# A change to a kernel

A Trainium2 kernel in raw Bass. Each change is traced through the code before it is run; then its result is given, and at the end why.

## The inputs

From the reference program:

~~~python
kernel_name = 'mk_adj_resnorm_d1_adj_768_e9c01b'
_drawn_inputs = setup_inputs
def setup_inputs(seed: int = 0):
    np.random.seed(seed)
    _w = jnp.asarray
    def _rec_inputs():
        import jax
        import jax.numpy as jnp
        _gk = jax.random.key(seed)
        x = -0.0001538 + 1 * jax.random.normal(jax.random.fold_in(_gk, 1), (128, 128, 768), jnp.float32)
        _a = jax.random.bernoulli(jax.random.fold_in(_gk, 2), 0.0625, (128, 128, 128))
        _af = _a.astype(jnp.float32)
        _af = _af * jax.random.uniform(jax.random.fold_in(_gk, 3), (128, 128, 128), jnp.float32, 0.05, 0.999992)
        adj = _af
        return x, adj
    x, adj = _rec_inputs()
    def _L0_gnn_setup():
        import jax, jax.numpy as jnp
        import numpy as np
        B, N, D, H = (8, 1024, 768, 12)
        HD = D // H
        def _split_heads(x):
            b, n, _ = x.shape
            return x.reshape(b, n, H, HD).transpose(0, 2, 1, 3)
        key = jax.random.key(seed)
        ks = jax.random.split(key, 10)
        input_graph = jax.random.normal(ks[0], (B, N, D), dtype=jnp.float32)
        u = jax.random.uniform(ks[1], (B, N, N), dtype=jnp.float32)
        keep = jax.random.uniform(ks[2], (B, N, N)) < 0.15
        adj = jnp.where(keep, u, 0.0)
        s = 1.0 / np.sqrt(D)
        Wq = jax.random.normal(ks[3], (D, D), dtype=jnp.float32) * s
        bq = jnp.zeros((D,), dtype=jnp.float32)
        Wk = jax.random.normal(ks[4], (D, D), dtype=jnp.float32) * s
        bk = jnp.zeros((D,), dtype=jnp.float32)
        Wv = jax.random.normal(ks[5], (D, D), dtype=jnp.float32) * s
        bv = jnp.zeros((D,), dtype=jnp.float32)
        beta = jnp.asarray(0.1, dtype=jnp.float32)
        return {'input_graph': input_graph, 'adj': adj, 'Wq': Wq, 'bq': bq, 'Wk': Wk, 'bk': bk, 'Wv': Wv, 'bv': bv, 'beta': beta}
    _L0_gnn_all = _L0_gnn_setup()
    _L0_gnn_in = {k: v for k, v in _L0_gnn_all.items() if k in ('Wq', 'bq', 'Wk', 'bk', 'Wv', 'bv', 'beta', )}
    del _L0_gnn_all
    return {
        "x": x,
        "adj": adj,
        "L0_gnn_Wq": _L0_gnn_in["Wq"],
        "L0_gnn_bq": _L0_gnn_in["bq"],
        "L0_gnn_Wk": _L0_gnn_in["Wk"],
        "L0_gnn_bk": _L0_gnn_in["bk"],
        "L0_gnn_Wv": _L0_gnn_in["Wv"],
        "L0_gnn_bv": _L0_gnn_in["bv"],
        "L0_gnn_beta": _L0_gnn_in["beta"],
    }
def setup_inputs(seed=0):
    import zlib
    import numpy as np
    out = dict(_drawn_inputs(seed))
    spreads = {'L0_gnn_bq': (0.0, 0.1), 'L0_gnn_bk': (0.0, 0.1), 'L0_gnn_bv': (0.0, 0.1)}
    factors = {}
    for name, (base, spread) in spreads.items():
        noise = np.random.default_rng([zlib.crc32(name.encode()), seed]).standard_normal(out[name].shape)
        drawn = base * np.exp(spread * noise) if base else spread * noise
        out[name] = jnp.asarray(drawn.astype(out[name].dtype))
    for name, factor in factors.items():
        out[name] = (out[name] * factor).astype(out[name].dtype)
    return out
~~~

## The kernel

This version passes the check below. Lines that stand in the diff are not repeated here, as marked.

~~~python
from contextlib import ExitStack
import concourse.bass as bass
from concourse import mybir
F32 = mybir.dt.float32
F32R = mybir.dt.float32r
ACT = mybir.ActivationFunctionType
ALU = mybir.AluOpType
AX = mybir.AxisListType
EPS = 1e-5
MASKED = -9000000000000000.0
def resnorm_attention(nc, x, adj, Wq, bq, Wk, bk, Wv, bv, beta, out):
    B, N, D = x.shape
    P = 128
    assert N == P and D % P == 0
    HD = 64
    HEADS = D // HD
    C = D // P
    PAIRS = HEADS // 2
    GB = 4
    GROUPS = B // GB
# ... lines 21 to 31 stand in the diff
    out_g = out.rearrange("(n g) r d -> n r g d", g=GB)
    adj_g = adj.rearrange("(n g) r k -> n r g k", g=GB)
    ctx = ExitStack()
    with ctx:
        def sb(name, shape, dt=F32):
            return ctx.enter_context(nc.sbuf_tensor(name, shape, dt))
        def sem(name):
            return ctx.enter_context(nc.semaphore(name))
        w_hi = sb("w_hi", [P, C, 3 * D], F32R)
        w_lo = sb("w_lo", [P, C, 3 * D], F32R)
        x_in = sb("x_in", [P, GB, D])
        xT_hi = sb("xT_hi", [P, C, ROWS], F32R)
        xT_lo = sb("xT_lo", [P, C, ROWS], F32R)
        y = sb("y", [P, GB, D])
        v = sb("v", [P, GB, HEADS, 2, HD], F32R)
        q_hi = sb("q_hi", [P, ROWS], F32R)
        q_lo = sb("q_lo", [P, ROWS], F32R)
        k_hi = sb("k_hi", [P, GB, 2, N], F32R)
        k_lo = sb("k_lo", [P, GB, 2, N], F32R)
        probs = sb("probs", [P, 2 * GB, N])
        pT_hi = sb("pT_hi", [P, GB, N], F32R)
        pT_lo = sb("pT_lo", [P, GB, N], F32R)
        mask = sb("mask", [P, GB, N])
        closed = sb("closed", [P, 2, N])
        ident = sb("ident", [P, P])
        bv_all = sb("bv_all", [P, D])
        bq_col = sb("bq_col", [P, PAIRS])
        bk_col = sb("bk_col", [P, PAIRS])
        beta_col = sb("beta_col", [P, 1])
        negmax = sb("negmax", [P, 2 * GB])
        rowsum = sb("rowsum", [P, 2 * GB])
        rinv = sb("rinv", [P, 2 * GB])
        stats = sb("stats", [P, GB, 2, 6])
        moments = sb("moments", [P, GB, 2])
        std = sb("std", [P, GB])
        rstd = sb("rstd", [P, GB])
# ... lines 68 to 77 stand in the diff
        small_loaded = sem("small_loaded")
        x_loaded = sem("x_loaded")
        adj_loaded = sem("adj_loaded")
        ident_zeroed = sem("ident_zeroed")
        ident_ready = sem("ident_ready")
        k_zeroed = sem("k_zeroed")
        bq_scaled = sem("bq_scaled")
        mask_step = sem("mask_step")
# ... lines 86 to 91 stand in the diff
        negmax_ready = sem("negmax_ready")
        exp_ready = sem("exp_ready")
        rinv_ready = sem("rinv_ready")
        probs_ready = sem("probs_ready")
        pT_ready = sem("pT_ready")
        pT_rounded = sem("pT_rounded")
        pT_split = sem("pT_split")
        attn_ready = sem("attn_ready")
        y_half = sem("y_half")
        y_added = sem("y_added")
        y_filled = sem("y_filled")
        y_free = sem("y_free")
        stats_done = sem("stats_done")
        var_ready = sem("var_ready")
        std_ready = sem("std_ready")
        rstd_ready = sem("rstd_ready")
        normed = sem("normed")
        waits_passed = sem("waits_passed")
        pieces = [(w, c, at) for w, at in ((Wv, 2 * D), (Wq, 0), (Wk, D)) for c in range(C)]
        def tile_of(i, k):
            return i * TILES + (FIRST_TILES + k)
        def halves(i, hp, half):
            return i * HALVES + (2 * hp + half + 1)
        def wait_alone(engine, semaphore, value):
            engine.wait_ge(semaphore, value)
            engine.sem_inc(waits_passed, 1)
        block = ctx.enter_context(nc.Block())
        @block.sync
        def _(sp):
            def load_x(i):
                sp.dma_start(x_in[:, :, :], x_g[i]).then_inc(x_loaded, 16)
            def load_adj(i):
                sp.dma_start(mask[:, :, :], adj_g[i]).then_inc(adj_loaded, 16)
            def store_y(i):
                wait_alone(sp, normed, i + 1)
                sp.dma_start(out_g[i], y[:, :, :]).then_inc(y_free, 16)
            load_x(0)
            for n, (w, c, _at) in enumerate(pieces):
                if n >= GB:
                    sp.wait_ge(w_split, n - GB + 1)
                sp.dma_start(y[:, n % GB, :], w[c * P:(c + 1) * P, :]).then_inc(w_loaded[n % GB], 16)
# ... lines 133 to 139 stand in the diff
                load_adj(i + 1)
                store_y(i)
            store_y(GROUPS - 1)
            sp.wait_ge(y_free, 16 * (GROUPS + 1))
        @block.gpsimd
        def _(pool):
            def make_mask(i):
                wait_alone(pool, adj_loaded, (i + 1) * 16)
                for r in range(GB // 2):
                    step = i * (3 * GB // 2) + 3 * r
                    part = mask[:, 2 * r:2 * r + 2, :]
                    pool.tensor_scalar(closed[:, :, :], part, 0.0, MASKED, ALU.is_le, ALU.mult).then_inc(mask_step, 1)
                    wait_alone(pool, mask_step, step + 1)
                    pool.tensor_scalar(part, part, beta_col[:, 0:1], None, ALU.mult).then_inc(mask_step, 1)
                    pool.wait_ge(mask_step, step + 2)
                    done = pool.tensor_tensor(part, part, closed[:, :, :], ALU.add)
                    done.then_inc(mask_step, 1)
                    wait_alone(pool, mask_step, step + 3)
                pool.sem_inc(mask_ready, 1)
            def fill_y(i):
                pool.wait_ge(y_free, i * 16 + 16)
                pool.wait_ge(x_loaded, i * 16 + 16)
                for g in range(GB):
                    done = pool.tensor_tensor(y[:, g, :], x_in[:, g, :], bv_all[:, :], ALU.add)
                done.then_inc(y_filled, 1)
            def normalise_probs(i, hp):
                for half in range(2):
                    pool.wait_ge(rinv_ready, halves(i, hp, half))
                    part = probs[:, half * GB:(half + 1) * GB, :]
                    scale = rinv[:, half * GB:(half + 1) * GB].unsqueeze(2).broadcast_to([P, GB, N])
                    pool.tensor_tensor(part, part, scale, ALU.mult).then_inc(probs_ready, 1)
            def group(i, last):
                normalise_probs(i, 0)
                fill_y(i)
                for hp in range(1, PAIRS):
                    normalise_probs(i, hp)
                if not last:
                    make_mask(i + 1)
            pool.dma_start(bv_all[:, :], bv.unsqueeze(0).broadcast_to([P, D])).then_inc(small_loaded, 16)
            pool.dma_start(beta_col[:, :], beta.unsqueeze(0).broadcast_to([P, 1])).then_inc(small_loaded, 16)
            pool.dma_start(bq_col[:, :], bq.rearrange("(n p) -> p n", p=P),
                           allow_slow_non_contiguous=True).then_inc(small_loaded, 16)
            pool.dma_start(bk_col[:, :], bk.rearrange("(n p) -> p n", p=P),
                           allow_slow_non_contiguous=True).then_inc(small_loaded, 16)
            pool.memset(ident[:, :], 0.0).then_inc(ident_zeroed, 1)
            pool.wait_ge(ident_zeroed, 1)
            pool.affine_select(out=ident[:, :], in_=ident[:, :], compare_op=ALU.not_equal, fill=1.0, base=0,
                               pattern=[[-1, P]], channel_multiplier=1).then_inc(ident_ready, 1)
            pool.memset(eps[:, :], EPS)
            pool.memset(k_hi[:, :, :, :].bitcast(F32), 0.0)
            pool.memset(k_lo[:, :, :, :].bitcast(F32), 0.0).then_inc(k_zeroed, 1)
            pool.wait_ge(small_loaded, 64)
            make_mask(0)
            with pool.Fori(0, GROUPS - 1) as i:
                group(i, False)
# ... lines 195 to 205 stand in the diff
                    pe.matmul(bank[:, :], hi, xT_lo[:, c, :], start=False, stop=False)
                    done = pe.matmul(bank[:, :], w_lo[:, c, at:at + P], xT_hi[:, c, :],
                                     start=False, stop=c == C - 1)
                if n == C:
# ... lines 210 to 217 stand in the diff
                    pe.matmul(bank[:, :VH], xT_hi[:, c, rows], w_hi[:, c, cols], start=c == 0, stop=False)
                    pe.matmul(bank[:, :VH], xT_hi[:, c, rows], w_lo[:, c, cols], start=False, stop=False)
# ... lines 220 to 231 stand in the diff
                pe.wait_ge(proj_lo, tile_of(i, Q_AT[hp] + 1) + 1)
                for g in range(GB):
                    to = score_ps[g // 2][:, (g % 2) * 2 * N:(g % 2 + 1) * 2 * N]
                    rows = slice(g * N, (g + 1) * N)
                    pe.matmul(to, q_hi[:, rows], k_hi[:, g, :, :], start=True, stop=False)
                    pe.matmul(to, q_hi[:, rows], k_lo[:, g, :, :], start=False, stop=False)
# ... lines 238 to 257 stand in the diff
            def group(i, last):
                for hp in range(PAIRS):
                    k = Q_AT[hp]
# ... lines 261 to 309 stand in the diff
            group(GROUPS - 1, True)
        @block.scalar
        def _(act):
            def q_rounded(i, hp):
                t = tile_of(i, Q_AT[hp])
# ... lines 315 to 321 stand in the diff
                act.wait_ge(proj_ready, tile_of(i, k) + 1)
# ... lines 323 to 355 stand in the diff
            def group(i, last):
                for hp in range(PAIRS):
                    if hp == PAIRS // 2:
                        for g in range(GB):
                            v_rounded(i, V1_AT + g, g, 1)
                    if hp >= 2:
                        pT_hi_of(i, hp - 2, 0)
                    q_rounded(i, hp)
# ... lines 364 to 396 stand in the diff
                               scale=SCALE if at == 0 else 1.0).then_inc(w_rounded, 1)
# ... lines 398 to 404 stand in the diff
        @block.vector
        def _(dve):
# ... lines 407 to 453 stand in the diff
                dve.reciprocal(rinv[:, part], rowsum[:, part]).then_inc(rinv_ready, 1)
            def add_to_y(i, hp, half):
                if hp == 0 and half == 0:
# ... lines 457 to 463 stand in the diff
            def y_stats(i, half):
                dve.wait_ge(y_added, halves(i, PAIRS - 1, half))
                for g in (2 * half, 2 * half + 1):
                    for s in range(2):
                        done = dve.bn_stats(stats[:, g, s, :], y[:, g, s * (D // 2):(s + 1) * (D // 2)])
                done.then_inc(stats_done, 1)
            def layernorm(i):
                wait_alone(dve, stats_done, 2 * i + 2)
                for g in range(GB):
                    done = dve.bn_aggr(moments[:, g, :], stats[:, g, :, :].rearrange("p s k -> p (s k)"))
                done.then_inc(var_ready, 1)
                dve.wait_ge(std_ready, i + 1)
                dve.reciprocal(rstd[:, :], std[:, :]).then_inc(rstd_ready, 1)
                dve.wait_ge(rstd_ready, i + 1)
                for g in range(GB):
                    done = dve.tensor_scalar(y[:, g, :], y[:, g, :], moments[:, g, 0:1], rstd[:, g:g + 1],
                                             ALU.subtract, ALU.mult)
                done.then_inc(normed, 1)
            def group(i, last):
                for hp in range(PAIRS):
                    if hp == PAIRS // 2:
                        for g in range(GB):
                            v_split(i, V1_AT + g, g, 1)
# ... lines 487 to 497 stand in the diff
                    k_split(i, hp)
                    if hp >= 2:
# ... lines 500 to 544 stand in the diff
            for n, (_w, c, at) in enumerate(pieces):
                dve.wait_ge(w_rounded, n + 1)
                dve.scalar_tensor_tensor(w_lo[:, c, at:at + D], y[:, n % GB, :], SCALE if at == 0 else 1.0,
                                         w_hi[:, c, at:at + D].bitcast(F32), ALU.mult,
                                         ALU.subtract).then_inc(w_split, 1)
# ... lines 550 to 556 stand in the diff
_INS = ["x", "adj", "L0_gnn_Wq", "L0_gnn_bq", "L0_gnn_Wk", "L0_gnn_bk", "L0_gnn_Wv", "L0_gnn_bv", "L0_gnn_beta"]
def kernel(**inputs):
    import numpy as _np
    import concourse.bacc as _bacc
    from concourse import mybir as _mybir
    from concourse.bass_utils import run_bass_kernel_spmd as _run
    nc = _bacc.Bacc("TRN2", target_bir_lowering=False, num_devices=1)
    arrays, args = {}, []
    for name in _INS:
        a = _np.ascontiguousarray(inputs[name])
        if a.ndim == 0:
            a = a.reshape(1)
        arrays[f"in_{name}_dram"] = a
        args.append(nc.dram_tensor(f"in_{name}_dram", a.shape, _mybir.dt.from_np(a.dtype), kind="ExternalInput").ap())
    args.append(nc.dram_tensor("out_0_dram", inputs["x"].shape, _mybir.dt.from_np(_np.dtype("float32")),
                               kind="ExternalOutput").ap())
    resnorm_attention(nc, *args)
    r = _run(nc, [arrays], core_ids=[0])
    return r.results[0]["out_0_dram"]
~~~

## The check

Each version is built for the chip and then run in the instruction-level simulator with its race detector on. The run must end, and the outputs must be finite and agree with the reference within bounds. A version can fail by a data race, a semaphore race, a deadlock, NaN or inf, wrong values, a read of memory that it has not written, or a refusal by the build. The simulator fills memory that was never written with NaN and refuses most reads of bytes that still belong to an earlier tile. The race detector takes semaphore waits and drains, with what follows from them, as order. Queue order serves between TensorE's matmuls and transposes, except in the row-tile case below; on another engine it does not order a compute instruction's write after an earlier compute instruction's read, whatever the distance. It also counts as data races, when nothing orders them, two engines on one PSUM bank and 32-partition quadrant, reads included; two matmuls from different row tiles of one tiling mode into one bank and quadrant; and two Pool instructions in which different Q7 cores both read or both write the same 16 partitions, the cores being counted from each operand's start partition. A wait on an engine's compute instruction covers its earlier compute instructions. Most reads of SBUF or PSUM bytes last written under another tensor's name are refused, padding included.

## Change 1, to the kernel above

~~~diff
--- before.py
+++ after.py
@@ -21,11 +21,14 @@
     ROWS = GB * N
     VH = D // 2
     SCALE = HD ** -0.5
+    BANKS = 4
     Q_AT = [0, 2, 4, 4 + 2 + GB, 4 + 4 + GB, 4 + 6 + GB]
     V1_AT = 6
-    X_AT = 2 * PAIRS + GB
-    V0_AT = X_AT + 2 * GB
-    TILES = V0_AT + GB
+    NEXT_AT = 2 * PAIRS + GB
+    X_AT = [NEXT_AT, NEXT_AT + 2, NEXT_AT + 5, NEXT_AT + 8]
+    V0_AT = [NEXT_AT + 4, NEXT_AT + 7, NEXT_AT + 10, NEXT_AT + 11]
+    TILES = NEXT_AT + 3 * GB
+    assert TILES % BANKS == 0
     FIRST_TILES = 3 * GB
     HALVES = 2 * PAIRS
     x_g = x.rearrange("(n g) r d -> n r g d", g=GB)
@@ -68,10 +71,10 @@
         eps = sb("eps", [P, 1])
         def bank(name):
             return ctx.enter_context(nc.psum_tensor(name, [P, 512], F32))
-        proj_ps = [bank("proj_ps0"), bank("proj_ps1")]
+        proj_ps = [bank(f"proj_ps{n}") for n in range(BANKS)]
         score_ps = [bank("score_ps0"), bank("score_ps1")]
-        pT_ps = [bank("pT_ps0"), bank("pT_ps1")]
-        attn_ps = [bank("attn_ps0"), bank("attn_ps1")]
+        pT_ps = bank("pT_ps")
+        attn_ps = bank("attn_ps")
         w_loaded = [sem(f"w_loaded{s}") for s in range(GB)]
         w_rounded = sem("w_rounded")
         w_split = sem("w_split")
@@ -86,6 +89,7 @@
         mask_ready = sem("mask_ready")
         proj_ready = sem("proj_ready")
         proj_hi = sem("proj_hi")
+        k_first_hi = sem("k_first_hi")
         proj_lo = sem("proj_lo")
         scores_ready = sem("scores_ready")
         scores_masked = sem("scores_masked")
@@ -133,7 +137,7 @@
                 if n == 0:
                     load_adj(0)
             with sp.Fori(0, GROUPS - 1) as i:
-                wait_alone(sp, proj_ready, tile_of(i, V0_AT - TILES))
+                wait_alone(sp, proj_ready, tile_of(i, X_AT[-1] + 2 - TILES))
                 wait_alone(sp, y_filled, i + 1)
                 load_x(i + 1)
                 wait_alone(sp, scores_masked, halves(i, PAIRS - 1, 1))
@@ -195,11 +199,11 @@
             group(GROUPS - 1, True)
         @block.tensor
         def _(pe):
-            def project(i, k, at, first, n, m):
+            def project(i, k, at, n, m):
                 t = tile_of(i, k)
-                bank = proj_ps[k % 2]
+                bank = proj_ps[k % BANKS]
                 if m == 0:
-                    pe.wait_ge(proj_lo, t - 1)
+                    pe.wait_ge(proj_lo, t - BANKS + 1)
                 for c in range(m, n):
                     hi = w_hi[:, c, at:at + P]
                     pe.matmul(bank[:, :], hi, xT_hi[:, c, :], start=c == 0, stop=False)
@@ -210,8 +214,8 @@
                     done.then_inc(proj_ready, 1)
             def project_v(i, k, g, v_half):
                 t = tile_of(i, k)
-                bank = proj_ps[k % 2]
-                pe.wait_ge(proj_lo, t if k == V0_AT or k == V0_AT - TILES else t - 1)
+                bank = proj_ps[k % BANKS]
+                pe.wait_ge(proj_lo, t - BANKS + 1 if v_half else tile_of(i, X_AT[g] + 2))
                 cols = slice(2 * D + v_half * VH, 2 * D + (v_half + 1) * VH)
                 rows = slice(g * N, (g + 1) * N)
                 for c in range(C):
@@ -220,12 +224,13 @@
                     done = pe.matmul(bank[:, :VH], xT_lo[:, c, rows], w_hi[:, c, cols],
                                      start=False, stop=c == C - 1)
                 done.then_inc(proj_ready, 1)
-            def transpose_x(i, k, g, x_half, wait=True):
+            def transpose_x(i, g, x_half, wait=True):
+                k = X_AT[g] + x_half
                 if wait:
-                    pe.wait_ge(proj_lo, tile_of(i, k) - 1)
+                    pe.wait_ge(proj_lo, tile_of(i, k) - BANKS + 1)
                 for j in range(C // 2):
                     c = x_half * (C // 2) + j
-                    done = pe.transpose(proj_ps[k % 2][:, j * N:(j + 1) * N], x_in[:, g, c * P:(c + 1) * P],
+                    done = pe.transpose(proj_ps[k % BANKS][:, j * N:(j + 1) * N], x_in[:, g, c * P:(c + 1) * P],
                                         ident[:, :])
                 done.then_inc(proj_ready, 1)
             def scores(i, hp):
@@ -238,20 +243,18 @@
                     done = pe.matmul(to, q_lo[:, rows], k_hi[:, g, :, :], start=False, stop=True)
                     if g % 2 == 1:
                         done.then_inc(scores_ready, 1)
-            def transpose_probs(i, hp):
-                for half in range(2):
-                    pe.wait_ge(probs_ready, halves(i, hp, half))
-                    for j in range(GB):
-                        done = pe.transpose(pT_ps[half][:, j * N:(j + 1) * N], probs[:, half * GB + j, :],
-                                            ident[:, :])
-                    done.then_inc(pT_ready, 1)
+            def transpose_probs(i, hp, half):
+                pe.wait_ge(probs_ready, halves(i, hp, half))
+                for j in range(GB):
+                    done = pe.transpose(pT_ps[:, j * N:(j + 1) * N], probs[:, half * GB + j, :], ident[:, :])
+                done.then_inc(pT_ready, 1)
             def attend(i, hp, half):
                 pe.wait_ge(pT_split, halves(i, hp, half))
-                if hp > 0:
-                    pe.wait_ge(y_added, halves(i, hp - 1, half))
+                if hp > 0 or half > 0:
+                    pe.wait_ge(y_added, halves(i, hp, half) - 1)
                 for j in range(GB):
                     g, h = 2 * half + j // 2, 2 * hp + j % 2
-                    to = attn_ps[half][:, j * 2 * HD:(j + 1) * 2 * HD]
+                    to = attn_ps[:, j * 2 * HD:(j + 1) * 2 * HD]
                     pe.matmul(to, pT_hi[:, j, :], v[:, g, h, :, :], start=True, stop=False)
                     done = pe.matmul(to, pT_lo[:, j, :], v[:, g, h, :, :], start=False, stop=True)
                 done.then_inc(attn_ready, 1)
@@ -261,49 +264,62 @@
                     if hp == PAIRS // 2:
                         for g in range(GB):
                             project_v(i, V1_AT + g, g, 1)
-                    project(i, k, hp * P, True, C // 2, 0)
-                    if hp >= 2:
-                        transpose_probs(i, hp - 2)
-                    project(i, k, hp * P, True, C, C // 2)
+                    project(i, k, hp * P, C // 2, 0)
+                    if hp >= 2:
+                        transpose_probs(i, hp - 2, 0)
+                    project(i, k, hp * P, C, C // 2)
                     if hp >= 1:
                         scores(i, hp - 1)
                     if hp >= 2:
                         attend(i, hp - 2, 0)
-                    project(i, k + 1, D + hp * P, True, C, 0)
+                        transpose_probs(i, hp - 2, 1)
+                    project(i, k + 1, D + hp * P, C, 0)
                     if hp >= 2:
                         attend(i, hp - 2, 1)
                 if last:
-                    transpose_probs(i, PAIRS - 2)
+                    transpose_probs(i, PAIRS - 2, 0)
                     scores(i, PAIRS - 1)
                     attend(i, PAIRS - 2, 0)
+                    transpose_probs(i, PAIRS - 2, 1)
                     attend(i, PAIRS - 2, 1)
-                    transpose_probs(i, PAIRS - 1)
+                    transpose_probs(i, PAIRS - 1, 0)
                     attend(i, PAIRS - 1, 0)
+                    transpose_probs(i, PAIRS - 1, 1)
                     attend(i, PAIRS - 1, 1)
                     return
                 pe.wait_ge(x_loaded, i * 16 + 32)
-                between = [lambda: transpose_probs(i, PAIRS - 2), lambda: scores(i, PAIRS - 1),
-                           lambda: attend(i, PAIRS - 2, 0), lambda: attend(i, PAIRS - 2, 1)]
-                for g in range(GB):
-                    transpose_x(i, X_AT + 2 * g, g, 0)
-                    transpose_x(i, X_AT + 2 * g + 1, g, 1)
-                    between[g]()
-                project_v(i, V0_AT, 0, 0)
-                project_v(i, V0_AT + 1, 1, 0)
-                transpose_probs(i, PAIRS - 1)
-                project_v(i, V0_AT + 2, 2, 0)
+                transpose_x(i, 0, 0)
+                transpose_x(i, 0, 1)
+                transpose_probs(i, PAIRS - 2, 0)
+                transpose_x(i, 1, 0)
+                scores(i, PAIRS - 1)
+                transpose_x(i, 1, 1)
+                attend(i, PAIRS - 2, 0)
+                transpose_probs(i, PAIRS - 2, 1)
+                project_v(i, V0_AT[0], 0, 0)
+                transpose_x(i, 2, 0)
+                transpose_x(i, 2, 1)
+                attend(i, PAIRS - 2, 1)
+                project_v(i, V0_AT[1], 1, 0)
+                transpose_x(i, 3, 0)
+                transpose_x(i, 3, 1)
+                transpose_probs(i, PAIRS - 1, 0)
+                project_v(i, V0_AT[2], 2, 0)
                 attend(i, PAIRS - 1, 0)
-                project_v(i, V0_AT + 3, 3, 0)
+                transpose_probs(i, PAIRS - 1, 1)
+                project_v(i, V0_AT[3], 3, 0)
                 attend(i, PAIRS - 1, 1)
             pe.wait_ge(x_loaded, 16)
             pe.wait_ge(ident_ready, 1)
-            for g in range(GB):
+            for g in range(2):
                 for x_half in range(2):
-                    k = X_AT + 2 * g + x_half - TILES
-                    transpose_x(0, k, g, x_half, wait=g > 0)
+                    transpose_x(-1, g, x_half, wait=False)
             pe.wait_ge(w_split, C)
             for g in range(GB):
-                project_v(0, V0_AT + g - TILES, g, 0)
+                project_v(-1, V0_AT[g], g, 0)
+                if g + 2 < GB:
+                    transpose_x(-1, g + 2, 0)
+                    transpose_x(-1, g + 2, 1)
             pe.wait_ge(w_split, 3 * C)
             with pe.Fori(0, GROUPS - 1) as i:
                 group(i, False)
@@ -315,7 +331,7 @@
                 act.wait_ge(proj_ready, t + 1)
                 if hp > 0:
                     act.wait_ge(scores_ready, halves(i, hp - 1, 1))
-                act.activation(q_hi[:, :], proj_ps[Q_AT[hp] % 2][:, :], ACT.Identity,
+                act.activation(q_hi[:, :], proj_ps[Q_AT[hp] % BANKS][:, :], ACT.Identity,
                                bias=bq_col[:, hp:hp + 1]).then_inc(proj_hi, 1)
             def k_rounded(i, hp):
                 k = Q_AT[hp] + 1
@@ -323,33 +339,31 @@
                 for h in range(2):
                     part = slice(h * HD, (h + 1) * HD)
                     done = act.activation(k_hi[part, :, h, :],
-                                          proj_ps[k % 2][part, :].rearrange("p (g n) -> p g n", g=GB),
+                                          proj_ps[k % BANKS][part, :].rearrange("p (g n) -> p g n", g=GB),
                                           ACT.Identity, bias=bk_col[part, hp:hp + 1])
-                done.then_inc(proj_hi, 1)
+                    done.then_inc(proj_hi if h == 1 else k_first_hi, 1)
             def v_rounded(i, k, g, v_half):
                 act.wait_ge(proj_ready, tile_of(i, k) + 1)
                 heads = slice(v_half * HEADS // 2, (v_half + 1) * HEADS // 2)
-                act.activation(v[:, g, heads, 0, :], proj_ps[k % 2][:, :VH].rearrange("p (h d) -> p h d", d=HD),
+                act.activation(v[:, g, heads, 0, :], proj_ps[k % BANKS][:, :VH].rearrange("p (h d) -> p h d", d=HD),
                                ACT.Copy).then_inc(proj_hi, 1)
-            def x_rounded(i, k, g, x_half):
+            def x_rounded(i, g, x_half):
+                k = X_AT[g] + x_half
                 act.wait_ge(proj_ready, tile_of(i, k) + 1)
                 chunks = slice(x_half * C // 2, (x_half + 1) * C // 2)
                 act.activation(xT_hi[:, chunks, g * N:(g + 1) * N],
-                               proj_ps[k % 2][:, :C // 2 * N].rearrange("p (c n) -> p c n", n=N),
+                               proj_ps[k % BANKS][:, :C // 2 * N].rearrange("p (c n) -> p c n", n=N),
                                ACT.Copy).then_inc(proj_hi, 1)
             def pT_hi_of(i, hp, half):
                 act.wait_ge(pT_ready, halves(i, hp, half))
-                if half == 1:
-                    act.wait_ge(attn_ready, halves(i, hp, 0))
-                act.activation(pT_hi[:, :, :], pT_ps[half][:, :].rearrange("p (j n) -> p j n", n=N),
+                act.activation(pT_hi[:, :, :], pT_ps[:, :].rearrange("p (j n) -> p j n", n=N),
                                ACT.Copy).then_inc(pT_rounded, 1)
-            def exps(i, hp):
-                for half in range(2):
-                    act.wait_ge(negmax_ready, halves(i, hp, half))
-                    for j in range(half * GB, (half + 1) * GB):
-                        done = act.activation(probs[:, j, :], probs[:, j, :], ACT.Exp, bias=negmax[:, j:j + 1],
-                                              accum_out=rowsum[:, j:j + 1])
-                    done.then_inc(exp_ready, 1)
+            def exps(i, hp, half):
+                act.wait_ge(negmax_ready, halves(i, hp, half))
+                for j in range(half * GB, (half + 1) * GB):
+                    done = act.activation(probs[:, j, :], probs[:, j, :], ACT.Exp, bias=negmax[:, j:j + 1],
+                                          accum_out=rowsum[:, j:j + 1])
+                done.then_inc(exp_ready, 1)
             def stds(i):
                 act.wait_ge(var_ready, i + 1)
                 act.activation(std[:, :], moments[:, :, 1], ACT.Sqrt, bias=eps[:, 0:1]).then_inc(std_ready, 1)
@@ -364,33 +378,40 @@
                     if hp >= 2:
                         pT_hi_of(i, hp - 2, 1)
                     if hp >= 1:
-                        exps(i, hp - 1)
+                        exps(i, hp - 1, 0)
+                        exps(i, hp - 1, 1)
                     k_rounded(i, hp)
                 if last:
                     pT_hi_of(i, PAIRS - 2, 0)
                     pT_hi_of(i, PAIRS - 2, 1)
-                    exps(i, PAIRS - 1)
+                    exps(i, PAIRS - 1, 0)
+                    exps(i, PAIRS - 1, 1)
                     pT_hi_of(i, PAIRS - 1, 0)
                     pT_hi_of(i, PAIRS - 1, 1)
                     stds(i)
                     return
-                for g in range(GB):
-                    x_rounded(i, X_AT + 2 * g, g, 0)
-                    x_rounded(i, X_AT + 2 * g + 1, g, 1)
-                    if g == 0:
-                        pT_hi_of(i, PAIRS - 2, 0)
+                x_rounded(i, 0, 0)
+                x_rounded(i, 0, 1)
+                pT_hi_of(i, PAIRS - 2, 0)
+                x_rounded(i, 1, 0)
+                x_rounded(i, 1, 1)
+                exps(i, PAIRS - 1, 0)
                 pT_hi_of(i, PAIRS - 2, 1)
-                exps(i, PAIRS - 1)
-                v_rounded(i, V0_AT, 0, 0)
-                v_rounded(i, V0_AT + 1, 1, 0)
+                exps(i, PAIRS - 1, 1)
+                v_rounded(i, V0_AT[0], 0, 0)
+                x_rounded(i, 2, 0)
+                x_rounded(i, 2, 1)
+                v_rounded(i, V0_AT[1], 1, 0)
+                x_rounded(i, 3, 0)
+                x_rounded(i, 3, 1)
                 pT_hi_of(i, PAIRS - 1, 0)
-                v_rounded(i, V0_AT + 2, 2, 0)
+                v_rounded(i, V0_AT[2], 2, 0)
                 pT_hi_of(i, PAIRS - 1, 1)
-                v_rounded(i, V0_AT + 3, 3, 0)
+                v_rounded(i, V0_AT[3], 3, 0)
                 stds(i)
-            for g in range(GB):
+            for g in range(2):
                 for x_half in range(2):
-                    x_rounded(0, X_AT + 2 * g + x_half - TILES, g, x_half)
+                    x_rounded(-1, g, x_half)
             for n, (_w, c, at) in enumerate(pieces):
                 act.wait_ge(w_loaded[n % GB], 16 * (n // GB + 1))
                 act.activation(w_hi[:, c, at:at + D], y[:, n % GB, :], ACT.Copy,
@@ -398,7 +419,10 @@
             act.wait_ge(bq_scaled, 1)
             act.wait_ge(k_zeroed, 1)
             for g in range(GB):
-                v_rounded(0, V0_AT + g - TILES, g, 0)
+                v_rounded(-1, V0_AT[g], g, 0)
+                if g + 2 < GB:
+                    x_rounded(-1, g + 2, 0)
+                    x_rounded(-1, g + 2, 1)
             with act.Fori(0, GROUPS - 1) as i:
                 group(i, False)
             group(GROUPS - 1, True)
@@ -407,47 +431,50 @@
             def q_split(i, hp):
                 t = tile_of(i, Q_AT[hp])
                 dve.wait_ge(proj_hi, t + 1)
-                dve.scalar_tensor_tensor(q_lo[:, :], proj_ps[Q_AT[hp] % 2][:, :], bq_col[:, hp:hp + 1],
+                dve.scalar_tensor_tensor(q_lo[:, :], proj_ps[Q_AT[hp] % BANKS][:, :], bq_col[:, hp:hp + 1],
                                          q_hi[:, :].bitcast(F32), ALU.add, ALU.subtract).then_inc(proj_lo, 1)
             def k_split(i, hp):
                 k = Q_AT[hp] + 1
-                dve.wait_ge(proj_hi, tile_of(i, k) + 1)
                 for h in range(2):
+                    if h == 0:
+                        dve.wait_ge(k_first_hi, i * PAIRS + (hp + 1))
+                    else:
+                        dve.wait_ge(proj_hi, tile_of(i, k) + 1)
                     part = slice(h * HD, (h + 1) * HD)
                     done = dve.scalar_tensor_tensor(k_lo[part, :, h, :],
-                                                    proj_ps[k % 2][part, :].rearrange("p (g n) -> p g n", g=GB),
+                                                    proj_ps[k % BANKS][part, :].rearrange("p (g n) -> p g n", g=GB),
                                                     bk_col[part, hp:hp + 1], k_hi[part, :, h, :].bitcast(F32),
                                                     ALU.add, ALU.subtract)
                 done.then_inc(proj_lo, 1)
             def v_split(i, k, g, v_half):
                 dve.wait_ge(proj_hi, tile_of(i, k) + 1)
                 heads = slice(v_half * HEADS // 2, (v_half + 1) * HEADS // 2)
-                dve.tensor_tensor(v[:, g, heads, 1, :], proj_ps[k % 2][:, :VH].rearrange("p (h d) -> p h d", d=HD),
+                dve.tensor_tensor(v[:, g, heads, 1, :], proj_ps[k % BANKS][:, :VH].rearrange("p (h d) -> p h d", d=HD),
                                   v[:, g, heads, 0, :].bitcast(F32), ALU.subtract).then_inc(proj_lo, 1)
-            def x_split(i, k, g, x_half):
+            def x_split(i, g, x_half):
+                k = X_AT[g] + x_half
                 dve.wait_ge(proj_hi, tile_of(i, k) + 1)
                 chunks = slice(x_half * C // 2, (x_half + 1) * C // 2)
                 rows = slice(g * N, (g + 1) * N)
                 dve.tensor_tensor(xT_lo[:, chunks, rows],
-                                  proj_ps[k % 2][:, :C // 2 * N].rearrange("p (c n) -> p c n", n=N),
+                                  proj_ps[k % BANKS][:, :C // 2 * N].rearrange("p (c n) -> p c n", n=N),
                                   xT_hi[:, chunks, rows].bitcast(F32), ALU.subtract).then_inc(proj_lo, 1)
             def pT_lo_of(i, hp, half):
                 dve.wait_ge(pT_rounded, halves(i, hp, half))
-                dve.tensor_tensor(pT_lo[:, :, :], pT_ps[half][:, :].rearrange("p (j n) -> p j n", n=N),
+                dve.tensor_tensor(pT_lo[:, :, :], pT_ps[:, :].rearrange("p (j n) -> p j n", n=N),
                                   pT_hi[:, :, :].bitcast(F32), ALU.subtract).then_inc(pT_split, 1)
-            def mask_scores(i, hp):
-                if hp == 0:
+            def mask_scores(i, hp, half):
+                if hp == 0 and half == 0:
                     dve.wait_ge(mask_ready, i + 1)
-                for half in range(2):
-                    dve.wait_ge(scores_ready, halves(i, hp, half))
-                    part = probs[:, half * GB:(half + 1) * GB, :]
-                    of_graph = mask[:, 2 * half:2 * half + 2, :].unsqueeze(2).broadcast_to([P, 2, 2, N])
-                    dve.tensor_tensor(part.rearrange("p (g h) n -> p g h n", h=2),
-                                      score_ps[half][:, :].rearrange("p (g h n) -> p g h n", h=2, n=N),
-                                      of_graph, ALU.add).then_inc(scores_masked, 1)
-                    dve.wait_ge(scores_masked, halves(i, hp, half))
-                    dve.tensor_reduce(negmax[:, half * GB:(half + 1) * GB], part, AX.X, ALU.max,
-                                      negate=True).then_inc(negmax_ready, 1)
+                dve.wait_ge(scores_ready, halves(i, hp, half))
+                part = probs[:, half * GB:(half + 1) * GB, :]
+                of_graph = mask[:, 2 * half:2 * half + 2, :].unsqueeze(2).broadcast_to([P, 2, 2, N])
+                dve.tensor_tensor(part.rearrange("p (g h) n -> p g h n", h=2),
+                                  score_ps[half][:, :].rearrange("p (g h n) -> p g h n", h=2, n=N),
+                                  of_graph, ALU.add).then_inc(scores_masked, 1)
+                dve.wait_ge(scores_masked, halves(i, hp, half))
+                dve.tensor_reduce(negmax[:, half * GB:(half + 1) * GB], part, AX.X, ALU.max,
+                                  negate=True).then_inc(negmax_ready, 1)
             def invert_sums(i, hp, half):
                 dve.wait_ge(exp_ready, halves(i, hp, half))
                 part = slice(half * GB, (half + 1) * GB)
@@ -457,7 +484,7 @@
                     dve.wait_ge(y_filled, i + 1)
                 dve.wait_ge(attn_ready, halves(i, hp, half))
                 to = y[:, 2 * half:2 * half + 2, hp * P:(hp + 1) * P].rearrange("p g (h d) -> p g h d", h=2)
-                parts = attn_ps[half][:, :].rearrange("p (g h s d) -> p s g h d", g=2, h=2, s=2)
+                parts = attn_ps[:, :].rearrange("p (g h s d) -> p s g h d", g=2, h=2, s=2)
                 dve.tensor_tensor(to, parts[:, 0], to, ALU.add).then_inc(y_half, 1)
                 dve.wait_ge(y_half, halves(i, hp, half))
                 dve.tensor_tensor(to, parts[:, 1], to, ALU.add).then_inc(y_added, 1)
@@ -487,11 +514,12 @@
                     if hp >= 2:
                         pT_lo_of(i, hp - 2, 0)
                     if hp >= 1:
-                        mask_scores(i, hp - 1)
+                        mask_scores(i, hp - 1, 0)
+                        mask_scores(i, hp - 1, 1)
                     q_split(i, hp)
                     if hp >= 2:
+                        add_to_y(i, hp - 2, 0)
                         pT_lo_of(i, hp - 2, 1)
-                        add_to_y(i, hp - 2, 0)
                     if hp >= 1:
                         invert_sums(i, hp - 1, 0)
                         invert_sums(i, hp - 1, 1)
@@ -500,45 +528,51 @@
                         add_to_y(i, hp - 2, 1)
                 if last:
                     pT_lo_of(i, PAIRS - 2, 0)
-                    mask_scores(i, PAIRS - 1)
+                    mask_scores(i, PAIRS - 1, 0)
+                    mask_scores(i, PAIRS - 1, 1)
+                    add_to_y(i, PAIRS - 2, 0)
                     pT_lo_of(i, PAIRS - 2, 1)
-                    add_to_y(i, PAIRS - 2, 0)
                     add_to_y(i, PAIRS - 2, 1)
                     invert_sums(i, PAIRS - 1, 0)
                     invert_sums(i, PAIRS - 1, 1)
                     pT_lo_of(i, PAIRS - 1, 0)
+                    add_to_y(i, PAIRS - 1, 0)
                     pT_lo_of(i, PAIRS - 1, 1)
-                    add_to_y(i, PAIRS - 1, 0)
                     y_stats(i, 0)
                     add_to_y(i, PAIRS - 1, 1)
                     y_stats(i, 1)
                     layernorm(i)
                     return
-                for g in range(GB):
-                    x_split(i, X_AT + 2 * g, g, 0)
-                    x_split(i, X_AT + 2 * g + 1, g, 1)
-                    if g == 0:
-                        pT_lo_of(i, PAIRS - 2, 0)
+                pT_lo_of(i, PAIRS - 2, 0)
+                x_split(i, 0, 0)
+                x_split(i, 0, 1)
+                mask_scores(i, PAIRS - 1, 0)
+                x_split(i, 1, 0)
+                mask_scores(i, PAIRS - 1, 1)
+                x_split(i, 1, 1)
+                add_to_y(i, PAIRS - 2, 0)
                 pT_lo_of(i, PAIRS - 2, 1)
-                mask_scores(i, PAIRS - 1)
-                add_to_y(i, PAIRS - 2, 0)
+                invert_sums(i, PAIRS - 1, 0)
+                v_split(i, V0_AT[0], 0, 0)
+                invert_sums(i, PAIRS - 1, 1)
+                x_split(i, 2, 0)
+                x_split(i, 2, 1)
                 add_to_y(i, PAIRS - 2, 1)
-                v_split(i, V0_AT, 0, 0)
-                invert_sums(i, PAIRS - 1, 0)
-                invert_sums(i, PAIRS - 1, 1)
-                v_split(i, V0_AT + 1, 1, 0)
+                v_split(i, V0_AT[1], 1, 0)
+                x_split(i, 3, 0)
+                x_split(i, 3, 1)
                 pT_lo_of(i, PAIRS - 1, 0)
-                v_split(i, V0_AT + 2, 2, 0)
+                v_split(i, V0_AT[2], 2, 0)
+                add_to_y(i, PAIRS - 1, 0)
                 pT_lo_of(i, PAIRS - 1, 1)
-                add_to_y(i, PAIRS - 1, 0)
                 y_stats(i, 0)
-                v_split(i, V0_AT + 3, 3, 0)
+                v_split(i, V0_AT[3], 3, 0)
                 add_to_y(i, PAIRS - 1, 1)
                 y_stats(i, 1)
                 layernorm(i)
-            for g in range(GB):
+            for g in range(2):
                 for x_half in range(2):
-                    x_split(0, X_AT + 2 * g + x_half - TILES, g, x_half)
+                    x_split(-1, g, x_half)
             dve.wait_ge(small_loaded, 64)
             dve.tensor_scalar(bq_col[:, :], bq_col[:, :], SCALE, None, ALU.mult).then_inc(bq_scaled, 1)
             dve.wait_ge(bq_scaled, 1)
@@ -550,7 +584,10 @@
             dve.wait_ge(w_split, len(pieces))
             dve.sem_inc(y_free, 16)
             for g in range(GB):
-                v_split(0, V0_AT + g - TILES, g, 0)
+                v_split(-1, V0_AT[g], g, 0)
+                if g + 2 < GB:
+                    x_split(-1, g + 2, 0)
+                    x_split(-1, g + 2, 1)
             with dve.Fori(0, GROUPS - 1) as i:
                 group(i, False)
             group(GROUPS - 1, True)
~~~

### Trace

1. The hunks in order.
 - Constants: BANKS = 4; NEXT_AT = 16; X_AT = [16,18,21,24]; V0_AT = [20,23,26,27]; TILES = 28.
 - PSUM: four proj_ps banks, single `pT_ps` and `attn_ps`.
 - New semaphore `k_first_hi`.
 - Sync: the x_in reload waits on a different proj_ready value.
 - PE project, project_v and transpose_x: bank k % 4 and new proj_lo waits.
 - PE transpose_probs is now per half; attend has a new y_added wait.
 - PE group and prologue are reordered.
 - ACT: k_rounded increments per half, pT_hi_of loses its attn_ready wait, exps is per half, and the order is new.
 - DVE: k_split has two waits, mask_scores is per half, and add_to_y(…,0) precedes pT_lo_of(…,1). Tail and prologue are reordered.

2. PSUM space and tile numbering. Banks: 4 + 2 + 1 + 1 = 8, which fills PSUM exactly. Tile positions 16..27 are x0 x0 x1 x1 v0 x2 x2 v1 x3 x3 v2 v3, and the PE, ACT and DVE tails all follow that order. TILES % 4 = 0 and FIRST_TILES = 12, so tile number and k share a bank residue. With i = -1, k = 16 gives tile 0 and k = 27 gives tile 11.

3. Are proj banks released before reuse? Tile t needs tile t-4 split, which is proj_lo >= t-3.
 - The prologue's tiles 0..3 use fresh banks.
 - v0 is t = 4 and waits 2 (needs 1 for the bank, 2 for xT of graph 0).
 - v1 is t = 7 and waits tile_of(-1,20) = 4, against need 4 and 4.
 - v2 is t = 10 and waits 7, against need 7 and 7.
 - v3 is t = 11 and waits 10, against need 8 and 10.
 - The first project, t = 12, waits 9. It also reads xT_lo from tile 9, and v3's earlier wait for 10 on the same in-order PE queue covers that.
 - The middle group repeats these with 28 added.

4. x_in reload: at i = 0, `tile_of(i, X_AT[-1] + 2 - TILES)` = 10, so tile 9, the last x transpose, has finished. y_filled covers Pool's read of x_in. That wait is sufficient.

5. k_first_hi: ACT increments once per pair, and DVE waits i*6 + hp + 1. For h = 1 it waits proj_hi. The last hp of group 0 waits 6, the first of group 1 waits 7. Each half's operands start at partition 0 or 64, the same within one instruction.

6. Single pT_ps: can PE overwrite it while ACT or DVE still reads? The PE order is transpose_probs(hp-2,0), attend(hp-2,0), transpose_probs(hp-2,1), attend(hp-2,1). Every attend waits pT_split of its half, and pT_lo_of itself waited on pT_rounded. Both readers are therefore finished before the next transpose. The dropped attn_ready wait in pT_hi_of protected pT_hi. Now pT_ready for half 1 is incremented by a PE instruction after attend(…,0), and PE matmuls complete in order, so `act.wait_ge(pT_ready, halves(i, hp, half))` covers it.

7. Single attn_ps: attend waits `y_added` at halves - 1, the previous reader. For (0,0) there is no such wait, but pT_split(i,0,0) comes from a DVE instruction after the previous group's last add_to_y, so it is ordered.

8. probs is one buffer, `probs = sb("probs", [P, 2 * GB, N])`, rewritten per pair. Who orders the next pair's write of half 1 after this pair's use of it? Take group 0, hp = 2, with the PE order from the new group:
 - project(…, C // 2, 0)
 - transpose_probs(0, 0, 0)
 - the rest of project
 - scores(0, 1)
 - attend(0, 0, 0)
 - transpose_probs(0, 0, 1)

 DVE at hp = 2 runs pT_lo_of(0,0,0), mask_scores(0,1,0), mask_scores(0,1,1), q_split. The last mask call waits `dve.wait_ge(scores_ready, halves(i, hp, half))` = 0 + 2 + 1 + 1 = 4. PE raises scores_ready to 4 within scores(0,1), before attend(0,0,0) and before transpose_probs(0,0,1). DVE may then write probs[:, 4:8, :] through `dve.tensor_tensor(part…, score_ps[half]…)`.

9. Does another wait order that write after PE's read of probs[:, 4:8, :]? Before mask_scores(0,1,1), DVE waits pT_rounded 1, mask_ready (earlier), scores_ready 3 and 4, and scores_masked 3. pT_rounded 1 comes from ACT after pT_ready 1, which is the half 0 transpose. None reaches the half 1 transpose, whose pT_ready increment is number 2. In the other direction, transpose_probs(0,0,1) waits probs_ready 2, and PE has waited pT_split 1 in attend(0,0,0); that comes from pT_lo_of, before the mask write in the DVE queue. Neither side waits on the other, so PE's read and DVE's write of the same SBUF bytes are unordered.

10. Pool is a second party. normalise_probs(0,0) for half 1 does `pool.tensor_tensor(part, part, scale, ALU.mult).then_inc(probs_ready, 1)`, raising probs_ready to 2. In the old order, transpose_probs waited for both halves before scores(0,1), so scores_ready carried Pool's completion to DVE. In the new order PE waited only probs_ready 1 before scores(0,1). Could scores itself carry it? Its printed wait is only on proj_lo, a DVE semaphore. Pool's half 1 read and write are therefore also unordered with DVE's write for pair 1. Half 0 is safe: transpose_probs(…,0) still precedes scores.

11. Later trips: hp = 3, 4, 5 repeat the pattern. In the tail, scores(i,5) precedes transpose_probs(i,4,1), while DVE's mask_scores(i,5,1) comes before pT_lo_of(i,4,1). The last group does likewise. The values would also suffer: half 1 of pair hp-2 can be replaced by raw masked scores of pair hp-1 before being transposed.

12. Could a deadlock stop the run earlier? Prologue: PE's first four transposes need no bank wait. ACT and DVE round and split those, then process the weights, and only then serve v0. PE merely waits at t = 8 for proj_lo 5. At hp = 2, pT_lo_of(0,0,0) needs only transpose half 0, the masks need scores(0,1), add_to_y(0,0,0) needs attend(0,0,0), and pT_lo_of(0,0,1) needs the following transpose. In the tail, x1's second transpose needs x_split(0,0), while DVE's preceding pT_lo_of(i,4,0) needs only a transpose that PE issues before it. attend(i,4,1) needs add_to_y(i,4,0), placed before pT_lo_of(i,4,1). No cycle appears.

13. Weighing: bank numbering, the shared pT and attention banks, and the first-half key semaphore all hold. The split of transpose_probs moved its half 1 past scores, while mask_scores for the next pair still runs both halves on scores_ready alone. That leaves probs[:, 4:8, :] with an unordered DVE write against Pool's access and PE's read, first at group 0, hp = 2. The missing order exists on every schedule, so the race detector is forecast to report it before any comparison of values.

Verdict before the run: it fails with a data race (chance of passing: 3 in 100).

### Result

The version failed with a data race.

~~~text
RaceCondition: Single-core race (core 0)
WRITE(probs) without proper synchronization with prior op READ(probs) which is PE instruction #223, but this WRITE is only synchronized with PE instructions through #214.
Prior Instruction I-573 :  PE Matmult wait:S[probs_ready]>=R[PE_tmp_570] out=[dt.float32@pT_ps_set:[[512, 128], [1, 128]]] in=[dt.float32@ident_set:[[128, 128], [1, 128]], dt.float32@probs_set+512:[[1024, 128], [1, 128]]] start_tensor_calc=True stop_tensor_calc=True is_transpose=True tile_size=(128, 128) tile_position=(0, 0) 
Current Instruction I-2305 : DVE TensorTensor wait:S[scores_ready]>=R[DVE_tmp_2302] out=[dt.float32@probs_set+512:[[1024, 128], [1, 512]]] in=[dt.float32@score_ps1_set:[[512, 128], [1, 512]], dt.float32@mask_set+256:[[512, 128], [128, 2], [0, 2], [1, 128]]] op=AluOpType.add  update:S[scores_masked]++1
~~~

## Trying a fix

Steps 8 and 9 found it: I-2305 is the half 1 mask write, I-573 the half 1 transpose, PE #223 against the covered #214. Steps 10 and 11 add Pool and both tails. Half 1's mask must follow `pT_lo_of(…, 1)`, whose `pT_rounded` wait carries Pool and PE.

~~~diff
--- before.py
+++ after.py
@@ -516,5 +516,4 @@
                     if hp >= 1:
                         mask_scores(i, hp - 1, 0)
-                        mask_scores(i, hp - 1, 1)
                     q_split(i, hp)
                     if hp >= 2:
@@ -522,4 +521,5 @@
                         pT_lo_of(i, hp - 2, 1)
                     if hp >= 1:
+                        mask_scores(i, hp - 1, 1)
                         invert_sums(i, hp - 1, 0)
                         invert_sums(i, hp - 1, 1)
@@ -530,7 +530,7 @@
                     pT_lo_of(i, PAIRS - 2, 0)
                     mask_scores(i, PAIRS - 1, 0)
-                    mask_scores(i, PAIRS - 1, 1)
                     add_to_y(i, PAIRS - 2, 0)
                     pT_lo_of(i, PAIRS - 2, 1)
+                    mask_scores(i, PAIRS - 1, 1)
                     add_to_y(i, PAIRS - 2, 1)
                     invert_sums(i, PAIRS - 1, 0)
@@ -549,8 +549,8 @@
                 mask_scores(i, PAIRS - 1, 0)
                 x_split(i, 1, 0)
-                mask_scores(i, PAIRS - 1, 1)
                 x_split(i, 1, 1)
                 add_to_y(i, PAIRS - 2, 0)
                 pT_lo_of(i, PAIRS - 2, 1)
+                mask_scores(i, PAIRS - 1, 1)
                 invert_sums(i, PAIRS - 1, 0)
                 v_split(i, V0_AT[0], 0, 0)
~~~

The chain probs_ready, pT_ready, pT_rounded now precedes each half 1 mask write. The new risk is `q_split` running before that mask: its proj_hi wait still carries ACT's scores_ready wait, so q_lo stays safe. The mask stays before `k_split`, which gates the next scores. ACT rounds half 1 of pT before the exps that need the moved mask, so no cycle appears. A hidden fault in left-out lines remains possible. Chance of passing: 88 in 100.

The patched version passed the check.

The run confirms the reordered queue passes in the loop and both tails, though no hunk was tested alone and a chip was not tried. It cures the fault and keeps the split transposes and single banks. It gives up half 1's masking ahead of `pT_lo_of(…, 1)`, and in the loop ahead of `q_split`. Another place, not tried, is PE's `group`, with `scores(i, hp - 1)` after `transpose_probs(i, hp - 2, 1)` in the loop and the matching move in both tails.

## Why change 1 failed

The rule comes from the check and the message: a compute instruction's write needs a wait or a drain that covers an earlier compute instruction's read of the same bytes, directly or through other engines, unless both are TensorE instructions that queue order serves. The original kernel was protected by transposing both halves before `scores`, in the loop and in both tails.

A chip would be exposed too: the Trainium skill's architecture overview calls unsynced concurrent access to one memory a real hazard, and the transpose could read the next pair's scores.

The trace in hindsight. The forecast of the failure was right. Steps 8 and 9 decided it.

Step 12 has one false statement: "x1's second transpose needs x_split(0,0)". Its k is 19, and `tile_of(i, k) - BANKS + 1` equals `tile_of(i, 16)`, so it needs splits through k = 15, which is `k_split(i, 5)`. `x_split(i, 0, 0)` is tile k = 16. The absence of a cycle there still holds.

The Pool race in step 10 follows from the code but is not named by the message. The patched version lacks it, because PE waits for `probs_ready` of half 1 before the transposes that `pT_ready` reports. The failing run settles the PE pair only: it stopped there, so it shows nothing of the tail cases of step 11. The patched version passed with those cases reordered as well.

To carry over. When part of a step moves behind another instruction on the same queue, check every writer that reuses the buffer: its wait on that other instruction no longer covers the moved part's read, nor what that part had waited for. Unless another wait covers them, the order has to be restored.
